# Moving the cross-half placement of the composed filter blocks from DMA to GpSimd copies, with its semaphore accounting

A Trainium2 kernel in raw Bass, reviewed for correctness before it was run.

## The reference

~~~python
import numpy as np
import jax
import jax.numpy as jnp
def _softmax(x, axis=-1):
    return jax.nn.softmax(x, axis=axis)
def _gelu(x):
    return jax.nn.gelu(x, approximate=True)
def _silu(x):
    return jax.nn.silu(x)
def _sigmoid(x):
    return jax.nn.sigmoid(x)
def _layernorm(x, axis=-1, eps=1e-05):
    m = jnp.mean(x, axis=axis, keepdims=True)
    v = jnp.var(x, axis=axis, keepdims=True)
    return (x - m) / jnp.sqrt(v + eps)
def _scatter_add(tgt, idx, src, axis=0):
    return tgt.at[idx].add(src)
def _segment_sum(src, seg, n):
    return jax.ops.segment_sum(src, seg, n)
kernel_name = 'mk_cond_resid_d1_seqx_r4_ac04f9'
def setup_inputs(seed: int=0):
    np.random.seed(seed)
    _w = jnp.asarray
    def _rec_inputs():
        import jax
        import jax.numpy as jnp
        _rk = jax.random.key(seed)
        x = -0.0003929 + 0.9999 * jax.random.normal(jax.random.fold_in(_rk, 1), (32, 64, 1024), jnp.float32)
        _lenS = 64 - jax.random.randint(jax.random.fold_in(_rk, 7), (32,), 0, max(1, 64 // 4) + 1, jnp.int32)
        _lenS2 = 64 - jax.random.randint(jax.random.fold_in(_rk, 8), (32,), 0, max(1, 64 // 4) + 1, jnp.int32)
        cond_512 = 0.00782532 + 1.00527 * jax.random.normal(jax.random.fold_in(_rk, 11), (32, 128), jnp.float32)
        return (x, cond_512)
    x, cond_512 = _rec_inputs()
    def _L0_cond_setup():
        import jax, jax.numpy as jnp
        from jax import lax
        import numpy as np
        CIN, COUT, K, STYLE_DIM = (64, 64, 3, 128)
        N_LAYERS = 4
        TYPES = ('same', 'upsample', 'same', 'downsample')
        SCALE = 1.0 / float(np.sqrt(CIN * K ** 2))
        EPS = 1e-08
        _BK = np.array([1.0, 3.0, 3.0, 1.0], dtype=np.float32)
        BLUR_K = _BK / _BK.sum()
        def _blur(x, kern, pad):
            B, C, _ = x.shape
            xp = jnp.pad(x, ((0, 0), (0, 0), (pad[0], pad[1])))
            w = jnp.broadcast_to(kern.astype(x.dtype)[None, None, :], (C, 1, kern.shape[0]))
            return lax.conv_general_dilated(xp, w, (1,), 'VALID', feature_group_count=C, dimension_numbers=('NCH', 'OIH', 'NCH'))
        def _conv_same(x, w):
            p = (K - 1) // 2
            return lax.conv_general_dilated(x[None], w, (1,), [(p, p)], dimension_numbers=('NCH', 'OIH', 'NCH'))[0]
        def _conv_down(x, w):
            return lax.conv_general_dilated(x[None], w, (2,), 'VALID', dimension_numbers=('NCH', 'OIH', 'NCH'))[0]
        def _conv_up(x, w_t):
            return lax.conv_transpose(x[None], w_t, (2,), 'VALID', dimension_numbers=('NCH', 'IOH', 'NCH'), transpose_kernel=True)[0]
        def _layer(x, style, w, b, mw, mb, typ):
            s = style @ mw.T + mb
            weight = SCALE * w * s[:, None, :, None]
            demod = lax.rsqrt(jnp.sum(weight * weight, axis=(2, 3)) + EPS)
            weight = weight * demod[:, :, None, None]
            blur_k = jnp.asarray(BLUR_K)
            if typ == 'same':
                out = jax.vmap(_conv_same)(x, weight) + b[None, :, None]
            elif typ == 'upsample':
                out = jax.vmap(_conv_up)(x, weight.transpose(0, 2, 1, 3)) + b[None, :, None]
                out = _blur(out, 2.0 * blur_k, (1, 1))
            elif typ == 'downsample':
                xb = _blur(x, blur_k, (2, 2))
                out = jax.vmap(_conv_down)(xb, weight) + b[None, :, None]
            else:
                raise NotImplementedError(typ)
            return out
        key = jax.random.key(seed)
        ks = jax.random.split(key, 6)
        B, L = (16, 1024)
        return {'x': jax.random.normal(ks[0], (B, CIN, L), dtype=jnp.float32), 'style': jax.random.normal(ks[1], (B, STYLE_DIM), dtype=jnp.float32), 'weights': jax.random.normal(ks[2], (N_LAYERS, COUT, CIN, K), dtype=jnp.float32), 'biases': jax.random.normal(ks[3], (N_LAYERS, COUT), dtype=jnp.float32) * 0.1, 'mod_w': jax.random.normal(ks[4], (N_LAYERS, CIN, STYLE_DIM), dtype=jnp.float32) / np.sqrt(STYLE_DIM), 'mod_b': 1.0 + 0.1 * jax.random.normal(ks[5], (N_LAYERS, CIN), dtype=jnp.float32)}
    _L0_cond_all = _L0_cond_setup()
    _L0_cond_in = {k: v for k, v in _L0_cond_all.items() if k in ('weights', 'biases', 'mod_w', 'mod_b')}
    del _L0_cond_all
    return {'x': x, 'cond_512': cond_512, 'L0_cond_weights': _L0_cond_in['weights'], 'L0_cond_biases': _L0_cond_in['biases'], 'L0_cond_mod_w': _L0_cond_in['mod_w'], 'L0_cond_mod_b': _L0_cond_in['mod_b']}
def reference(x, cond_512, L0_cond_weights, L0_cond_biases, L0_cond_mod_w, L0_cond_mod_b):
    import jax
    import jax.numpy as jnp
    def _L0_cond_ref(x, style, weights, biases, mod_w, mod_b):
        import jax, jax.numpy as jnp
        from jax import lax
        import numpy as np
        CIN, COUT, K, STYLE_DIM = (64, 64, 3, 128)
        N_LAYERS = 4
        TYPES = ('same', 'upsample', 'same', 'downsample')
        SCALE = 1.0 / float(np.sqrt(CIN * K ** 2))
        EPS = 1e-08
        _BK = np.array([1.0, 3.0, 3.0, 1.0], dtype=np.float32)
        BLUR_K = _BK / _BK.sum()
        def _blur(x, kern, pad):
            B, C, _ = x.shape
            xp = jnp.pad(x, ((0, 0), (0, 0), (pad[0], pad[1])))
            w = jnp.broadcast_to(kern.astype(x.dtype)[None, None, :], (C, 1, kern.shape[0]))
            return lax.conv_general_dilated(xp, w, (1,), 'VALID', feature_group_count=C, dimension_numbers=('NCH', 'OIH', 'NCH'))
        def _conv_same(x, w):
            p = (K - 1) // 2
            return lax.conv_general_dilated(x[None], w, (1,), [(p, p)], dimension_numbers=('NCH', 'OIH', 'NCH'))[0]
        def _conv_down(x, w):
            return lax.conv_general_dilated(x[None], w, (2,), 'VALID', dimension_numbers=('NCH', 'OIH', 'NCH'))[0]
        def _conv_up(x, w_t):
            return lax.conv_transpose(x[None], w_t, (2,), 'VALID', dimension_numbers=('NCH', 'IOH', 'NCH'), transpose_kernel=True)[0]
        def _layer(x, style, w, b, mw, mb, typ):
            s = style @ mw.T + mb
            weight = SCALE * w * s[:, None, :, None]
            demod = lax.rsqrt(jnp.sum(weight * weight, axis=(2, 3)) + EPS)
            weight = weight * demod[:, :, None, None]
            blur_k = jnp.asarray(BLUR_K)
            if typ == 'same':
                out = jax.vmap(_conv_same)(x, weight) + b[None, :, None]
            elif typ == 'upsample':
                out = jax.vmap(_conv_up)(x, weight.transpose(0, 2, 1, 3)) + b[None, :, None]
                out = _blur(out, 2.0 * blur_k, (1, 1))
            elif typ == 'downsample':
                xb = _blur(x, blur_k, (2, 2))
                out = jax.vmap(_conv_down)(xb, weight) + b[None, :, None]
            else:
                raise NotImplementedError(typ)
            return out
        out = x
        for i, typ in enumerate(TYPES):
            out = _layer(out, style, weights[i], biases[i], mod_w[i], mod_b[i], typ)
        return out
    x = x + _L0_cond_ref(x, cond_512, L0_cond_weights, L0_cond_biases, L0_cond_mod_w, L0_cond_mod_b)
    return x
_drawn_inputs = setup_inputs
def setup_inputs(seed=0):
    import zlib
    import numpy as np
    out = dict(_drawn_inputs(seed))
    spreads = {}
    factors = {}
    for name, (base, spread) in spreads.items():
        noise = np.random.default_rng([zlib.crc32(name.encode()), seed]).standard_normal(out[name].shape)
        drawn = base * np.exp(spread * noise) if base else spread * noise
        out[name] = jnp.asarray(drawn.astype(out[name].dtype))
    for name, factor in factors.items():
        out[name] = (out[name] * factor).astype(out[name].dtype)
    return out
~~~

## The kernel before

This version passed the check below.

~~~python
from contextlib import ExitStack
import concourse.bass as bass
from concourse import mybir
F32 = mybir.dt.float32
ACT = mybir.ActivationFunctionType
ALU = mybir.AluOpType
AX_X = mybir.AxisListType.X
P = 128
BLUR = (1, 3, 3, 1)
BLURS = (1, 6, 15, 20, 15, 6, 1)
V_S0, V_A0, V_B0, V_E1, V_E2, V_D3, V_SB1, V_SB2, NVEC = range(9)
W_S0, W_D3, W_C, NPV = range(4)
def modulated_conv_kernel(nc, x, cond, weights, biases, mod_w, mod_b, out):
    B, C, L = x.shape
    LAYERS, _, _, K = weights.shape
    STYLE = cond.shape[1]
    PAIRS = B // 2
    SCALE2 = 1.0 / (C * K * K)
    SCALE = float(SCALE2 ** 0.5)
    EPS = 1e-8
    BP = B + 2
    NR, NA, NF, NH = 3, 2, 5, 7
    EDGE = 3
    XW = L + 6
    NO, NE = 258, 259
    NM = 255
    BASE = 508
    NX, NO_T = 4, 4
    ctx = ExitStack()
    with ctx:
        def sb(name, shape, dt=F32):
            return ctx.enter_context(nc.sbuf_tensor(name, shape, dt))
        def ps(name, shape):
            return ctx.enter_context(nc.psum_tensor(name, shape, F32))
        def sem(name):
            return ctx.enter_context(nc.semaphore(name))
        def bufs(make, name, n, *a):
            return [make(f"{name}{s}", *a) for s in range(n)]
        ident = sb("ident", [P, P])
        wn = sb("wn", [C, LAYERS, C, K])
        mwn = sb("mwn", [P, 2, STYLE])
        cn = sb("cn", [B, STYLE])
        bn = sb("bn", [LAYERS, 2, C])
        biases2 = sb("biases2", [P, 2, LAYERS])
        mbias, bias = biases2[:, 0], biases2[:, 1]
        mwT = sb("mwT", [P, LAYERS, 2, C])
        cT = sb("cT", [P, B])
        style = sb("style", [P, LAYERS, B])
        style2 = sb("style2", [P, LAYERS, B])
        wsq = sb("wsq", [C, LAYERS, C, K])
        wsum = sb("wsum", [C, LAYERS, C])
        wsumT = sb("wsumT", [C, LAYERS, 2, C])
        dt_ = sb("dt_", [P, LAYERS, B])
        dq = sb("dq", [P, LAYERS, B])
        dr = sb("dr", [P, LAYERS, B])
        da = sb("da", [P, LAYERS, B])
        dm = sb("dm", [P, LAYERS, B])
        vec = sb("vec", [P, NVEC, BP])
        pvec = sb("pvec", [P, NPV, PAIRS])
        coef = sb("coef", [C, len(BLURS) + len(BLUR), 1])
        prod = sb("prod", [C, K, len(BLURS), C])
        blur1 = sb("blur1", [C, 2 * NF, C])
        blur = sb("blur", [C, 2, 6, C])
        F_st = sb("F_st", [P, NF, C])
        V_st = sb("V_st", [P, 2, P])
        G_mv = sb("G_mv", [P, NA, C])
        w0T = sb("w0T", [P, K, C])
        sqrt_warm = sb("sqrt_warm", [P, 1])
        y_st = sb("y_st", [P, 6, C])
        z_st = sb("z_st", [P, 3, P])
        o_st = sb("o_st", [P, 3, C])
        xe = sb("xe", [C, 2, B, 8])
        xse = sb("xse", [C, 2, B, 8])
        x0e = sb("x0e", [P, 2, B, 7])
        ye = sb("ye", [P, 2, B, 6])
        ze = sb("ze", [P, 2, B, 5])
        yc = sb("yc", [P, B])
        zc = sb("zc", [P, B])
        oc = sb("oc", [P, B])
        oe = sb("oe", [C, B, 2, EDGE])
        oep = sb("oep", [P, PAIRS, 2, EDGE])
        xin = bufs(sb, "xin", NX, [P, XW])
        w0s = bufs(sb, "w0s", 2, [P, K, C])
        u = [bufs(sb, f"u{s}_", 2, [P, 3, 260]) for s in range(2)]
        A_sb = sb("A_sb", [P, NA, 2, C])
        R_sb = bufs(sb, "R_sb", 2, [P, NR, C])
        Hw = bufs(sb, "Hw", 2, [P, 2, NH + 3, C])
        t_sb = bufs(sb, "t_sb", 2, [P, 2, NM])
        r_sb = bufs(sb, "r_sb", 2, [P, 2, 2, NM])
        ot = bufs(sb, "ot", NO_T, [P, L])
        p_m2 = ps("p_m2", [P, 2, 512])
        p_m13 = ps("p_m13", [P, 2, 2, 256])
        p_lo = ps("p_lo", [P, 2, 512])
        p_le = ps("p_le", [P, 2, 512])
        p_R, p_H = p_le[:, 0], p_le[:, 1]
        padded = sem("padded")
        zeroed = sem("zeroed")
        ident_made = sem("ident_made")
        w_loaded = sem("w_loaded")
        mw_loaded = sem("mw_loaded")
        cond_loaded = sem("cond_loaded")
        mb_loaded = sem("mb_loaded")
        b_loaded = sem("b_loaded")
        e_loaded = sem("e_loaded")
        x_loaded = bufs(sem, "x_loaded", NX)
        put = {n: sem(f"put_{n}") for n in ("styleT", "w0T", "w2T", "wsumT", "mbias", "bias", "style", "demod",
                                            "GT", "FT", "oT", "x0e", "ye", "ze", "oe", "yc", "zc", "oc")}
        coef_made = sem("coef_made")
        blur_step = sem("blur_step")
        blurred = {n: sem(f"blurred_{n}") for n in ("1_twice", "3", "1")}
        copied = {n: sem(f"copied_{n}") for n in ("styleT", "wsumT", "w0T", "G_mv", "V_st", "F_st", "w2T", "o_st")}
        made = {n: sem(f"made_{n}") for n in ("wsum", "style2", "dt", "s0", "bias", "vec", "y_st", "D3",
                                              "zc", "xse", "x0e", "ye", "ze", "yc", "c", "oe", "oep")}
        dve_step = sem("dve_step")
        act_step = sem("act_step")
        sqrt_done = sem("sqrt_done")
        w0s_made = sem("w0s_made")
        lo_done = sem("lo_done")
        le_done = sem("le_done")
        uo_made = sem("uo_made")
        ud_made = sem("ud_made")
        A_made = sem("A_made")
        R_done = sem("R_done")
        R_evac = sem("R_evac")
        H_done = sem("H_done")
        H_evac = sem("H_evac")
        H_sums = sem("H_sums")
        H_placed = bufs(sem, "H_placed", 2)
        m2_done = sem("m2_done")
        m13_done = sem("m13_done")
        t_made = sem("t_made")
        r_made = sem("r_made")
        out_made = sem("out_made")
        edge_put = sem("edge_put")
        stored = bufs(sem, "stored", NO_T)
        def wait(eng, s, value):
            if value > 0:
                eng.wait_ge(s, value)
        def col(v, n):
            return vec[:, v, n:n + 1]
        def pcol(v, p):
            return pvec[:, v, p:p + 1]
        block = ctx.enter_context(nc.Block())
        @block.gpsimd
        def _(pool):
            pool.memset(ident[:], 0.0).then_inc(zeroed, 1)
            pool.wait_ge(zeroed, 1)
            pool.affine_select(out=ident[:], in_=ident[:], compare_op=ALU.not_equal, fill=1.0, base=0,
                               pattern=[[-1, P]], channel_multiplier=1).then_inc(ident_made, 1)
            for j, v in enumerate(BLURS + BLUR):
                pool.memset(coef[:, j], float(v)).then_inc(coef_made, 1)
            for t in (blur1, blur, z_st, xe, x0e, ye, ze):
                pool.memset(t[:], 0.0).then_inc(zeroed, 1)
            pool.wait_ge(zeroed, 8)
            pool.wait_ge(w_loaded, 16)
            pool.wait_ge(coef_made, len(BLURS + BLUR))
            n_step = 0
            for dst, layer, j0, n, name in ((blur1[:], 1, 0, len(BLURS), "1_twice"),
                                            (blur[:, 1], 3, len(BLURS), len(BLUR), "3"),
                                            (blur[:, 0], 1, len(BLURS), len(BLUR), "1")):
                for k in range(K):
                    pool.tensor_tensor(prod[:, k, 0:n], wn[:, layer, :, k].unsqueeze(1).to_broadcast([C, n, C]),
                                       coef[:, j0:j0 + n].to_broadcast([C, n, C]), ALU.mult).then_inc(blur_step, 1)
                    n_step += 1
                for k in range(K):
                    pool.wait_ge(blur_step, n_step)
                    pool.tensor_tensor(dst[:, k:k + n], dst[:, k:k + n], prod[:, k, 0:n], ALU.add)\
                        .then_inc(blurred[name] if k == K - 1 else blur_step, 1)
                    n_step += k < K - 1
                pool.wait_ge(blurred[name], 1)
                if name == "1_twice":
                    pool.wait_ge(made["s0"], 1)
                    pool.wait_ge(e_loaded, 32)
                    for side in range(2):
                        pool.tensor_tensor(xse[:, side], xe[:, side],
                                           vec[0:C, V_S0, 0:B].unsqueeze(2).to_broadcast([C, B, 8]), ALU.mult)\
                            .then_inc(made["xse"], 1)
            pool.wait_ge(made["oep"], 2)
            for p in range(PAIRS):
                wait(pool, stored[p % NO_T], 16 * (p // NO_T))
                ends = ot[p % NO_T][:]
                ends = bass.AP(ends.tensor, ends.offset, [list(ends.ap[0]), [L - EDGE, 2], [1, EDGE]])
                pool.tensor_copy(ends, oep[:, p]).then_inc(edge_put, 1)
        @block.sync
        def _(sp):
            sp.dma_start(wn[:], weights.rearrange("l o i k -> o l i k")).then_inc(w_loaded, 16)
            sp.dma_start(mwn[:], mod_w.rearrange("(t l) c s -> (l c) t s", t=2)).then_inc(mw_loaded, 16)
            sp.dma_start(cn[:], cond).then_inc(cond_loaded, 16)
            sp.dma_start(bn[:, 0, :], mod_b).then_inc(mb_loaded, 16)
            sp.dma_start(bn[:, 1, :], biases).then_inc(b_loaded, 16)
            def load(p):
                wait(sp, le_done, p - NX + 1)
                wait(sp, r_made, p - NX + 1)
                sp.dma_start(xin[p % NX][:, 1:1 + L], x[2 * p:2 * p + 2].rearrange("a c l -> (a c) l"))\
                    .then_inc(x_loaded[p % NX], 16)
            def place_H(p):
                w = Hw[p % 2]
                sp.wait_ge(H_sums, p + 1)
                sp.wait_ge(H_evac, p + 1)
                sp.dma_start(w[C:P, 1], w[0:C, 0]).then_inc(H_placed[p % 2], 16)
                sp.dma_start(w[0:C, 1], w[C:P, 0]).then_inc(H_placed[p % 2], 16)
            def store(p):
                sp.wait_ge(out_made, 2 * (p + 1))
                sp.wait_ge(edge_put, p + 1)
                sp.dma_start(out[2 * p:2 * p + 2].rearrange("a c l -> (a c) l"), ot[p % NO_T][:])\
                    .then_inc(stored[p % NO_T], 16)
            sp.wait_ge(padded, NX)
            load(0)
            load(1)
            sp.wait_ge(zeroed, 5)
            sp.dma_start(xe[:, 0, :, 1:8], x[:, :, 0:7].rearrange("b c n -> c b n")).then_inc(e_loaded, 16)
            sp.dma_start(xe[:, 1, :, 0:7], x[:, :, L - 7:L].rearrange("b c n -> c b n")).then_inc(e_loaded, 16)
            load(2)
            load(3)
            place_H(0)
            place_H(1)
            for p in range(PAIRS):
                if p + 4 < PAIRS:
                    load(p + 4)
                if p > 0:
                    store(p - 1)
                if p + 2 < PAIRS:
                    place_H(p + 2)
            store(PAIRS - 1)
            for s in range(NO_T):
                sp.wait_ge(stored[s], 16 * (PAIRS // NO_T))
        @block.tensor
        def _(pe):
            def taps_transposed(l, c0):
                for k in range(K):
                    for h in range(2):
                        ins = pe.matmul(p_m13[h * C:(h + 1) * C, 0, c0 // 256, c0 % 256 + k * C:c0 % 256 + (k + 1) * C],
                                        wn[:, l, :, k], ident[0:C, 0:C], start=True, stop=True)
                return ins
            def biases_down(j, bank):
                for h in range(2):
                    ins = pe.matmul(bank[h * C:(h + 1) * C, 0:LAYERS], bn[:, j, :], ident[0:LAYERS, 0:LAYERS],
                                    start=True, stop=True)
                return ins
            pe.wait_ge(ident_made, 1)
            pe.wait_ge(w_loaded, 16)
            taps_transposed(0, 0).then_inc(put["w0T"], 1)
            pe.wait_ge(mw_loaded, 16)
            pe.wait_ge(cond_loaded, 16)
            for t in range(2):
                pe.transpose(p_m2[:, 0, t * P:(t + 1) * P], mwn[:, t, :], ident[:])
            pe.transpose(p_m2[:, 0, 2 * P:2 * P + B], cn[:], ident[0:B, 0:B]).then_inc(put["styleT"], 1)
            pe.wait_ge(mb_loaded, 16)
            biases_down(0, p_le[:, 0]).then_inc(put["mbias"], 1)
            pe.wait_ge(b_loaded, 16)
            biases_down(1, p_le[:, 1]).then_inc(put["bias"], 1)
            pe.wait_ge(made["wsum"], 1)
            for l in range(LAYERS):
                ins = pe.transpose(p_lo[0:C, 0, l * C:(l + 1) * C], wsum[:, l, :], ident[0:C, 0:C])
            ins.then_inc(put["wsumT"], 1)
            pe.wait_ge(copied["styleT"], 1)
            for l in range(LAYERS):
                ins = pe.matmul(p_m2[:, 1, l * B:(l + 1) * B], mwT[:, l].rearrange("p a c -> p (a c)"), cT[:],
                                start=True, stop=True)
            ins.then_inc(put["style"], 1)
            pe.wait_ge(zeroed, 2)
            for h, blk, k in ((0, 0, 2), (1, 0, None), (0, 1, 0), (1, 1, 1)):
                ins = pe.matmul(p_m13[h * C:(h + 1) * C, 1, 0, blk * C:(blk + 1) * C], wn[:, 3, :, 0 if k is None else k],
                                blur1[:, 2 * NF - 1] if k is None else ident[0:C, 0:C], start=True, stop=True)
            ins.then_inc(put["GT"], 1)
            pe.wait_ge(copied["wsumT"], 1)
            pe.wait_ge(made["style2"], 1)
            for l in range(LAYERS):
                ins = pe.matmul(p_m2[:, 0, l * B:(l + 1) * B], wsumT[:, l].rearrange("p a c -> p (a c)"),
                                style2[0:C, l, :], start=True, stop=True)
            ins.then_inc(put["demod"], 1)
            def layer0(p, bank, n, first, done):
                for k in range(K):
                    for s in range(2):
                        rows = slice(s * C, (s + 1) * C)
                        for h in range(2):
                            i0 = h * BASE + first + k
                            ins = pe.matmul(bank[h * C:(h + 1) * C, s, 0:n], w0s[p % 2][rows, k, :],
                                            xin[p % NX][rows, i0:i0 + 2 * n - 1:2], start=(k == 0),
                                            stop=(k == K - 1), skip_group_check=True)
                ins.then_inc(done, 1)
            def layer0_odd(p):
                pe.wait_ge(w0s_made, p + 1)
                pe.wait_ge(x_loaded[p % NX], 16 * (p // NX + 1))
                wait(pe, uo_made, 2 * p)
                layer0(p, p_lo, NO, 1, lo_done)
            def layer0_even(p):
                wait(pe, ud_made, 2 * p)
                wait(pe, R_evac, 2 * min(p + 1, PAIRS))
                wait(pe, H_evac, min(p + 1, PAIRS))
                wait(pe, H_sums, min(p + 1, PAIRS))
                layer0(p, p_le, NE, 0, le_done)
            def compose_R(p):
                pe.wait_ge(A_made, 2 * (p + 1))
                wait(pe, R_evac, 2 * p)
                pe.wait_ge(ud_made, 2 * max(p, 1))
                for st in range(2):
                    ins = pe.matmul(p_R[:, st * 2 * C:(st + NA) * 2 * C], V_st[:, st, :],
                                    A_sb[:].rearrange("p a s c -> p (a s c)"), start=(st == 0), stop=(st == 1),
                                    skip_group_check=True)
                ins.then_inc(R_done, 1)
            def compose_H(p):
                wait(pe, H_evac, p)
                wait(pe, H_sums, p)
                pe.wait_ge(R_evac, 2 * (p + 1))
                for c in range(NF):
                    for s in range(2):
                        ins = pe.matmul(p_H[s * C:(s + 1) * C, c * C:(c + NR) * C], F_st[:, c, :],
                                        R_sb[s][:].rearrange("p a c -> p (a c)"), start=(c == 0), stop=(c == NF - 1),
                                        skip_group_check=True)
                ins.then_inc(H_done, 1)
            def tap(p, h, s, blk):
                return Hw[p % 2][h * C:(h + 1) * C, 0 if h == s else 1, blk, :]
            def product(p, bank, j, blocks):
                for k, blk in enumerate(blocks):
                    for s in range(2):
                        for h in range(2):
                            ins = pe.matmul(bank(h)[s * C:(s + 1) * C], tap(p, h, s, blk),
                                            u[p % 2][s][h * C:(h + 1) * C, j, k:k + NM], start=(k == 0),
                                            stop=(k == len(blocks) - 1), skip_group_check=True)
                return ins
            def product_2(p):
                pe.wait_ge(H_placed[p % 2], 32 * (p // 2 + 1))
                pe.wait_ge(uo_made, 2 * (p + 1))
                wait(pe, t_made, p)
                product(p, lambda h: p_m2[:, h, 0:NM], 1, (7, 8, 9, 0)).then_inc(m2_done, 1)
            def product_1(p):
                pe.wait_ge(ud_made, 2 * (p + 1))
                wait(pe, out_made, 2 * p)
                product(p, lambda h: p_m13[:, h, 0, 0:NM], 0, (6, 4, 2, 0))
            def product_3(p):
                product(p, lambda h: p_m13[:, h, 1, 0:NM], 2, (5, 3, 1)).then_inc(m13_done, 1)
            pe.wait_ge(copied["w0T"], 1)
            layer0_odd(0)
            pe.wait_ge(made["bias"], 1)
            wait(pe, w0s_made, 1)
            layer0(0, p_le, NE, 0, le_done)
            pe.wait_ge(made["vec"], 1)
            pe.wait_ge(blurred["1_twice"], 1)
            for m in range(NF):
                ins = pe.transpose(p_m2[:, 1, m * C:(m + 1) * C],
                                   blur1[:, 2 * m:2 * m + 2, :].rearrange("p t i -> p (t i)"), ident[0:C, 0:C])
            ins.then_inc(put["FT"], 1)
            taps_transposed(2, 256).then_inc(put["w2T"], 1)
            pe.wait_ge(made["dt"], 1)
            for k in range(K):
                for h in range(2):
                    ins = pe.matmul(p_m2[h * C:(h + 1) * C, 0, 0:B], wn[:, 1, :, k], vec[0:C, V_B0, 0:B],
                                    start=(k == 0), stop=(k == K - 1), skip_group_check=True)
            ins.then_inc(put["yc"], 1)
            pe.wait_ge(copied["V_st"], 1)
            pe.wait_ge(ud_made, 2)
            compose_R(0)
            pe.wait_ge(copied["w2T"], 1)
            pe.wait_ge(made["yc"], 1)
            for k in range(3):
                ins = pe.matmul(p_m13[:, 0, 0, 0:B], z_st[:, k, :], yc[:], start=(k == 0), stop=(k == 2))
            ins.then_inc(put["zc"], 1)
            pe.wait_ge(copied["F_st"], 1)
            compose_H(0)
            pe.wait_ge(blurred["3"], 1)
            pe.wait_ge(copied["G_mv"], 1)
            for m in range(3):
                ins = pe.transpose(p_m13[:, 1, 0, m * C:(m + 1) * C],
                                   blur[:, 1, 2 * m:2 * m + 2, :].rearrange("p t i -> p (t i)"), ident[0:C, 0:C])
            ins.then_inc(put["oT"], 1)
            compose_R(1)
            pe.wait_ge(made["zc"], 1)
            pe.wait_ge(copied["o_st"], 1)
            for k in range(3):
                for h in range(2):
                    ins = pe.matmul(p_m13[h * C:(h + 1) * C, 1, 0, 0:B], o_st[:, k, :], zc[:], start=(k == 0),
                                    stop=(k == 2), skip_group_check=True)
            ins.then_inc(put["oc"], 1)
            compose_H(1)
            pe.wait_ge(zeroed, 8)
            p_e = p_m2[:, 0]
            def edge_x0():
                pe.wait_ge(made["xse"], 2)
                pe.wait_ge(made["yc"], 1)
                for k in range(K):
                    for side in range(2):
                        ins = pe.matmul(p_e[side * C:(side + 1) * C, 0:B * 6], w0T[0:C, k, :],
                                        xse[:, side, :, k:k + 6], start=(k == 0), stop=(k == K - 1),
                                        skip_group_check=True)
                ins.then_inc(put["x0e"], 1)
            def edge_y():
                pe.wait_ge(made["x0e"], 1)
                pe.wait_ge(made["y_st"], 1)
                for k, rows in ((0, P), (2, C)):
                    c = 4 - 2 * k
                    ins = pe.matmul(p_e[:, 0:2 * B * 5], y_st[0:rows, c:c + 2, :].rearrange("p a c -> p (a c)"),
                                    x0e[0:rows, :, :, k:k + 5], start=(k == 0), stop=(k == 2))
                ins.then_inc(put["ye"], 1)
            def edge_z():
                pe.wait_ge(made["ye"], 1)
                for k in range(3):
                    ins = pe.matmul(p_e[:, 0:2 * B * 4], z_st[:, k, :], ye[:, :, :, k:k + 4],
                                    start=(k == 0), stop=(k == 2))
                ins.then_inc(put["ze"], 1)
            def edge_out():
                pe.wait_ge(made["ze"], 1)
                for k in range(3):
                    for side in range(2):
                        ins = pe.matmul(p_e[side * C:(side + 1) * C, 0:B * EDGE], o_st[:, k, :],
                                        ze[:, side, :, k:k + EDGE], start=(k == 0), stop=(k == 2),
                                        skip_group_check=True)
                ins.then_inc(put["oe"], 1)
            edge_x0()
            for p in range(PAIRS):
                if p + 1 < PAIRS:
                    layer0_odd(p + 1)
                    layer0_even(p + 1)
                if p == 0:
                    pe.wait_ge(made["x0e"], 1)
                if p == 1:
                    pe.wait_ge(made["ze"], 1)
                if p == 2:
                    pe.wait_ge(made["oe"], 1)
                product_2(p)
                if p + 2 < PAIRS:
                    compose_R(p + 2)
                product_1(p)
                if p == 0:
                    pe.wait_ge(t_made, 1)
                    edge_y()
                if p == 1:
                    pe.wait_ge(t_made, 2)
                    edge_out()
                product_3(p)
                if p + 2 < PAIRS:
                    compose_H(p + 2)
                if p == 0:
                    edge_z()
        @block.scalar
        def _(act):
            def copy(o, a, signal=act_step):
                act.activation(o, a, ACT.Copy).then_inc(signal, 1)
            act.wait_ge(padded, 1)
            act.activation(sqrt_warm[:], xin[0][:, 0:1], ACT.Sqrt)
            act.wait_ge(put["w0T"], 1)
            copy(w0T[:], p_m13[:, 0, 0, 0:3 * C].rearrange("p (k c) -> p k c", c=C), copied["w0T"])
            act.wait_ge(put["styleT"], 1)
            copy(cT[:], p_m2[:, 0, 2 * P:2 * P + B])
            for h in range(2):
                copy(mwT[:, :, h, :], p_m2[:, 0, 0:2 * P].rearrange("p (l c) -> p l c", c=C),
                     copied["styleT"] if h else act_step)
            act.wait_ge(put["wsumT"], 1)
            for h in range(2):
                copy(wsumT[:, :, h, :], p_lo[0:C, 0, 0:LAYERS * C].rearrange("p (l c) -> p l c", c=C),
                     copied["wsumT"] if h else act_step)
            act.wait_ge(put["GT"], 1)
            copy(G_mv[:], p_m13[:, 1, 0, 0:NA * C].rearrange("p (a c) -> p a c", c=C), copied["G_mv"])
            def scale_w0(p):
                wait(act, le_done, p - 1)
                act.activation(w0s[p % 2][:], w0T[:], ACT.Copy, scale=pcol(W_S0, p)).then_inc(w0s_made, 1)
            def make_A(p):
                wait(act, R_done, p)
                for s in range(2):
                    act.activation(A_sb[:, :, s], G_mv[:], ACT.Copy, scale=col(V_E2, p * 2 + s)).then_inc(A_made, 1)
            def evac_R(p):
                act.wait_ge(R_done, p + 1)
                wait(act, H_done, p)
                for s in range(2):
                    act.activation(R_sb[s][:], p_R[:, 0:NR * 2 * C].rearrange("p (a s c) -> p a s c", s=2, c=C)[:, :, s],
                                   ACT.Copy, scale=col(V_E1, p * 2 + s)).then_inc(R_evac, 1)
            def evac_odd(p):
                act.wait_ge(lo_done, p + 1)
                wait(act, m13_done, p - 1)
                for s in range(2):
                    act.activation(u[p % 2][s][:, 1, 0:NO], p_lo[:, s, 0:NO], ACT.Copy, scale=col(V_A0, p * 2 + s))\
                       .then_inc(uo_made, 1)
            def evac_H(p):
                act.wait_ge(H_done, p + 1)
                wait(act, m13_done, p - 1)
                wait(act, H_placed[p % 2], 32 * (p // 2))
                act.activation(Hw[p % 2][:, 0, 0:NH], p_H[:, 0:NH * C].rearrange("p (a c) -> p a c", c=C), ACT.Copy)\
                   .then_inc(H_evac, 1)
            def scale_2(p):
                act.wait_ge(m2_done, p + 1)
                wait(act, r_made, p - 1)
                act.activation(t_sb[p % 2][:], p_m2[:, :, 0:NM], ACT.Identity, scale=pcol(W_D3, p), bias=pcol(W_C, p))\
                   .then_inc(t_made, 1)
            act.wait_ge(copied["w0T"], 1)
            act.wait_ge(made["s0"], 1)
            scale_w0(0)
            scale_w0(1)
            act.wait_ge(w_loaded, 16)
            act.wait_ge(padded, NX + 2)
            V = [wn[:, 2, :, K - 1 - b] for b in range(K)]
            copy(V_st[0:C, 0, 0:C], V[0])
            copy(V_st[C:P, 0, 0:C], V[1])
            copy(V_st[C:P, 0, C:P], V[0])
            copy(V_st[0:C, 1, 0:C], V[2])
            copy(V_st[0:C, 1, C:P], V[1])
            copy(V_st[C:P, 1, C:P], V[2], copied["V_st"])
            act.wait_ge(made["dt"], 1)
            act.activation(dq[:], dt_[:], ACT.Sqrt).then_inc(sqrt_done, 1)
            act.wait_ge(made["vec"], 1)
            act.wait_ge(copied["G_mv"], 1)
            make_A(0)
            evac_odd(0)
            act.wait_ge(put["FT"], 1)
            act.activation(F_st[:], p_m2[:, 1, 0:NF * C].rearrange("p (a c) -> p a c", c=C), ACT.Copy,
                           scale=1.0 / 32).then_inc(copied["F_st"], 1)
            act.wait_ge(zeroed, 4)
            act.wait_ge(put["w2T"], 1)
            w2T = p_m13[:, 0, 1, 0:3 * C].rearrange("p (k c) -> p k c", c=C)
            copy(z_st[C:P, 0, 0:C], w2T[C:P, 0])
            copy(z_st[0:C, 1, 0:C], w2T[0:C, 1])
            copy(z_st[0:C, 1, C:P], w2T[0:C, 0])
            copy(z_st[C:P, 1, 0:C], w2T[C:P, 2])
            copy(z_st[C:P, 1, C:P], w2T[C:P, 1])
            copy(z_st[0:C, 2, C:P], w2T[0:C, 2], copied["w2T"])
            evac_R(0)
            make_A(1)
            evac_H(0)
            act.wait_ge(put["oT"], 1)
            act.activation(o_st[:], p_m13[:, 1, 0, 0:3 * C].rearrange("p (a c) -> p a c", c=C), ACT.Copy,
                           scale=0.125).then_inc(copied["o_st"], 1)
            evac_R(1)
            make_A(2)
            evac_H(1)
            for p in range(PAIRS):
                if p + 1 < PAIRS:
                    evac_odd(p + 1)
                if p + 2 < PAIRS:
                    scale_w0(p + 2)
                if p == 0:
                    act.wait_ge(made["c"], 2)
                scale_2(p)
                if p + 2 < PAIRS:
                    evac_R(p + 2)
                if p + 3 < PAIRS:
                    make_A(p + 3)
                if p + 2 < PAIRS:
                    evac_H(p + 2)
        @block.vector
        def _(dve):
            n_step = [0]
            last = [None]
            def step(ins, name=None):
                if name:
                    ins.then_inc(made[name], 1)
                    last[0] = (made[name], 1)
                else:
                    n_step[0] += 1
                    ins.then_inc(dve_step, 1)
                    last[0] = (dve_step, n_step[0])
            def then():
                dve.wait_ge(*last[0])
            def tt(o, a, b, op, name=None):
                step(dve.tensor_tensor(o, a, b, op), name)
            def ts(o, a, s1, s2=None, op0=ALU.mult, op1=ALU.bypass, name=None):
                if s2 is None:
                    step(dve.tensor_scalar(o, a, s1, None, op0), name)
                else:
                    step(dve.tensor_scalar(o, a, s1, s2, op0, op1), name)
            def stt(o, a, s1, b, op0, op1, name=None):
                step(dve.scalar_tensor_tensor(out=o, in0=a, scalar=s1, in1=b, op0=op0, op1=op1), name)
            for b in range(NX):
                dve.memset(xin[b][:, 0:1], 0.0)
                dve.memset(xin[b][:, 1 + L:XW], 0.0).then_inc(padded, 1)
            for t in (vec, V_st):
                dve.memset(t[:], 0.0).then_inc(padded, 1)
            dve.wait_ge(w_loaded, 16)
            tt(wsq[:], wn[:], wn[:], ALU.mult)
            then()
            step(dve.tensor_reduce(wsum[:], wsq[:], AX_X, ALU.add), "wsum")
            dve.wait_ge(put["mbias"], 1)
            ts(mbias, p_le[:, 0, 0:LAYERS], 1.0)
            then()
            dve.wait_ge(put["bias"], 1)
            ts(bias, p_le[:, 1, 0:LAYERS], 1.0, name="bias")
            dve.wait_ge(put["style"], 1)
            dve.wait_ge(padded, NX + 1)
            tt(style[:], p_m2[:, 1, 0:LAYERS * B].rearrange("p (l b) -> p l b", b=B),
               mbias.unsqueeze(2).to_broadcast([P, LAYERS, B]), ALU.add)
            then()
            ts(pvec[0:C, W_S0], style[0:C, 0, 0:B:2], 1.0)
            ts(pvec[C:P, W_S0], style[C:P, 0, 1:B:2], 1.0)
            ts(vec[:, V_S0, 0:B], style[:, 0, :], 1.0, name="s0")
            tt(style2[:], style[:], style[:], ALU.mult, "style2")
            def make_diffs(p):
                for s in range(2):
                    dve.wait_ge(le_done, p + 1)
                    dve.wait_ge(uo_made, 2 * p + s + 1)
                    wait(dve, m13_done, p - 1)
                    even = p_le[:, s, 0:NO]
                    even = bass.AP(even.tensor, even.offset, [list(even.ap[0]), [1, 2], [1, NO]])
                    dve.scalar_tensor_tensor(out=u[p % 2][s][:, 0:3:2, 0:NO], in0=even, scalar=col(V_A0, p * 2 + s),
                                             in1=u[p % 2][s][:, 1, 0:NO].unsqueeze(1).to_broadcast([P, 2, NO]),
                                             op0=ALU.mult, op1=ALU.subtract).then_inc(ud_made, 1)
            def sum_taps(p):
                dve.wait_ge(H_evac, p + 1)
                w = Hw[p % 2]
                even = p_H[:, 2 * C:8 * C].rearrange("p (a t c) -> p a t c", t=2, c=C)[:, :, 0]
                dve.tensor_tensor(w[:, 0, 9:6:-1], even, w[:, 0, 1:6:2], ALU.add).then_inc(H_sums, 1)
            def add_x(p):
                dve.wait_ge(t_made, p + 1)
                wait(dve, out_made, 2 * (p - 1))
                xs = xin[p % NX][:, EDGE + 1:]
                xs = bass.AP(xs.tensor, xs.offset, [list(xs.ap[0]), [BASE, 2], [2, NM], [1, 2]])
                dve.tensor_tensor(r_sb[p % 2][:].rearrange("p h a m -> p h m a"), xs,
                                  t_sb[p % 2][:].unsqueeze(3).to_broadcast([P, 2, NM, 2]), ALU.add).then_inc(r_made, 1)
            def finish(p):
                dve.wait_ge(m13_done, p + 1)
                dve.wait_ge(r_made, p + 1)
                wait(dve, stored[p % NO_T], 16 * (p // NO_T))
                for h in range(2):
                    n0 = EDGE + h * BASE
                    o = ot[p % NO_T][:, n0 + 2 * h:n0 + 2 * NM].rearrange("p (m a) -> p a m", a=2)
                    dve.scalar_tensor_tensor(out=o, in0=p_m13[:, h, :, h:NM], scalar=pcol(W_D3, p),
                                             in1=r_sb[p % 2][:, h, :, h:NM], op0=ALU.mult, op1=ALU.add)\
                       .then_inc(out_made, 1)
            dve.wait_ge(put["demod"], 1)
            ts(dt_[:], p_m2[:, 0, 0:LAYERS * B].rearrange("p (l b) -> p l b", b=B), SCALE2, EPS,
               ALU.mult, ALU.add, "dt")
            dve.wait_ge(sqrt_done, 1)
            step(dve.reciprocal(dr[:], dq[:]))
            then()
            tt(da[:], dr[:], dr[:], ALU.mult)
            then()
            tt(da[:], da[:], dt_[:], ALU.mult)
            then()
            ts(da[:], da[:], -0.5 * SCALE, 1.5 * SCALE, ALU.mult, ALU.add)
            then()
            tt(dm[:], dr[:], da[:], ALU.mult)
            then()
            tt(vec[:, V_E2, 0:B], style[:, 3, :], dm[:, 2, :], ALU.mult)
            tt(vec[:, V_E1, 0:B], style[:, 2, :], style[:, 1, :], ALU.mult)
            tt(vec[:, V_A0, 0:B], dm[:, 1, :], dm[:, 0, :], ALU.mult)
            ts(vec[:, V_B0, 0:B], dm[:, 1, :], bias[:, 0:1], name="vec")
            ts(vec[:, V_D3, 0:B], dm[:, 3, :], 1.0)
            ts(pvec[0:C, W_D3], dm[0:C, 3, 0:B:2], 1.0)
            ts(pvec[C:P, W_D3], dm[C:P, 3, 1:B:2], 1.0)
            ts(vec[:, V_SB1, 0:B], style[:, 2, :], bias[:, 1:2])
            ts(vec[:, V_SB2, 0:B], style[:, 3, :], bias[:, 2:3])
            then()
            make_diffs(0)
            dve.wait_ge(put["yc"], 1)
            tt(yc[:], p_m2[:, 0, 0:B], vec[:, V_E1, 0:B], ALU.mult)
            then()
            stt(yc[:], vec[:, V_SB1, 0:B], 2.0, yc[:], ALU.mult, ALU.add, "yc")
            dve.wait_ge(put["zc"], 1)
            tt(zc[:], p_m13[:, 0, 0, 0:B], vec[:, V_E2, 0:B], ALU.mult)
            then()
            tt(zc[:], zc[:], vec[:, V_SB2, 0:B], ALU.add, "zc")
            sum_taps(0)
            def bc(v, rows, width):
                return vec[rows, v, 0:B].unsqueeze(2).to_broadcast([rows.stop - rows.start, B, width])
            lo, all_ = slice(0, C), slice(0, P)
            dve.wait_ge(put["oc"], 1)
            tt(oc[:], p_m13[:, 1, 0, 0:B], vec[:, V_D3, 0:B], ALU.mult)
            then()
            for s in range(2):
                rows = slice(s * C, (s + 1) * C)
                ts(pvec[rows, W_C], oc[rows, s:B:2], bias[rows, 3:4], op0=ALU.add, name="c")
            sum_taps(1)
            dve.wait_ge(blurred["1"], 1)
            ts(y_st[0:C], blur[:, 0], 0.25)
            ts(y_st[C:P, 2:6], blur[:, 0, 0:4], 0.25, name="y_st")
            dve.wait_ge(zeroed, 8)
            def edge(dst, src, rows, width, scale, offset, name, times=1.0):
                d = [dst[:, side, :, 1 - side:1 - side + width] for side in range(2)]
                for side in range(2):
                    tt(d[side], src(side, width), bc(scale, rows, width), ALU.mult)
                then()
                for side in range(2):
                    stt(d[side], bc(offset, rows, width), times, d[side], ALU.mult, ALU.add,
                        name if side and name else None)
            def one_after_the_other(side, width):
                return p_m2[:, 0, side * B * width:(side + 1) * B * width].rearrange("p (b n) -> p b n", n=width)
            def one_below_the_other(side, width):
                return p_m2[side * C:(side + 1) * C, 0, 0:B * width].rearrange("p (b n) -> p b n", n=width)
            def edge_x0():
                dve.wait_ge(put["x0e"], 1)
                edge(x0e[0:C], one_below_the_other, lo, 6, V_A0, V_B0, None)
                then()
                ts(x0e[C:P, :, :, 0:6], x0e[0:C, :, :, 1:7], 1.0, name="x0e")
            def edge_y():
                dve.wait_ge(put["ye"], 1)
                edge(ye, one_after_the_other, all_, 5, V_E1, V_SB1, None, 2.0)
                then()
                stt(ye[0:C, 0, :, 1], vec[0:C, V_SB1, 0:B], -0.25, ye[0:C, 0, :, 1], ALU.mult, ALU.add)
                stt(ye[C:P, 1, :, 4], vec[C:P, V_SB1, 0:B], -0.25, ye[C:P, 1, :, 4], ALU.mult, ALU.add, "ye")
            def edge_z():
                dve.wait_ge(put["ze"], 1)
                edge(ze, one_after_the_other, all_, 4, V_E2, V_SB2, "ze")
            def edge_out():
                dve.wait_ge(put["oe"], 1)
                for op in range(3):
                    for side in range(2):
                        d = oe[:, :, side, :]
                        if op == 0:
                            tt(d, one_below_the_other(side, EDGE), bc(V_D3, lo, EDGE), ALU.mult)
                        elif op == 1:
                            ts(d, d, bias[0:C, 3:4], op0=ALU.add)
                        else:
                            first = 4 if side else 1
                            tt(d, d, xe[:, side, :, first:first + EDGE], ALU.add, "oe" if side else None)
                    then()
                for s in range(2):
                    ts(oep[s * C:(s + 1) * C], oe[:, s:B:2], 1.0, name="oep")
            edge_x0()
            for p in range(PAIRS):
                if p + 1 < PAIRS:
                    make_diffs(p + 1)
                add_x(p)
                if p == 0:
                    edge_y()
                if p == 1:
                    edge_out()
                finish(p)
                if p + 2 < PAIRS:
                    sum_taps(p + 2)
                if p == 0:
                    edge_z()
_INS = ["x", "cond_512", "L0_cond_weights", "L0_cond_biases", "L0_cond_mod_w", "L0_cond_mod_b"]
def kernel(**inputs):
    import numpy as _np
    import concourse.bacc as _bacc
    from concourse import mybir as _mybir
    from concourse.bass_utils import run_bass_kernel_spmd as _run
    nc = _bacc.Bacc("TRN2", target_bir_lowering=False, num_devices=1)
    arrays, args = {}, []
    for name in _INS:
        a = _np.ascontiguousarray(inputs[name])
        arrays[f"in_{name}_dram"] = a
        args.append(nc.dram_tensor(f"in_{name}_dram", a.shape, _mybir.dt.from_np(a.dtype), kind="ExternalInput").ap())
    shape = inputs["x"].shape
    args.append(nc.dram_tensor("out_0_dram", shape, _mybir.dt.float32, kind="ExternalOutput").ap())
    modulated_conv_kernel(nc, *args)
    r = _run(nc, [arrays], core_ids=[0])
    return r.results[0]["out_0_dram"]
~~~

## The change

Each pair's composed taps in `Hw` are needed in a second copy with the two 64-partition halves exchanged, so that both row halves of the array can serve both samples. The change replaces the two SBUF-to-SBUF DMAs per pair on the sync queue with two GpSimd `tensor_copy` instructions, avoiding the fixed DMA completion cost and leaving the sync queue to loads and stores. One semaphore `H_placed`, counting two per pair, replaces two semaphores that counted 32 per use. GpSimd places the first three pairs before it needs the edge results, then places pair `p + 3` after writing the edge columns of pair `p`.

~~~diff
--- before.py
+++ after.py
@@ -124,9 +124,9 @@
         R_evac = sem("R_evac")
         H_done = sem("H_done")
         H_evac = sem("H_evac")
         H_sums = sem("H_sums")
-        H_placed = bufs(sem, "H_placed", 2)
+        H_placed = sem("H_placed")
         m2_done = sem("m2_done")
         m13_done = sem("m13_done")
         t_made = sem("t_made")
         r_made = sem("r_made")
@@ -174,14 +174,28 @@
                     for side in range(2):
                         pool.tensor_tensor(xse[:, side], xe[:, side],
                                            vec[0:C, V_S0, 0:B].unsqueeze(2).to_broadcast([C, B, 8]), ALU.mult)\
                             .then_inc(made["xse"], 1)
+            def place_H(p):
+                w = Hw[p % 2]
+                pool.wait_ge(H_sums, p + 1)
+                pool.wait_ge(H_evac, p + 1)
+                wait(pool, m13_done, p - 1)
+                pool.tensor_copy(w[C:P, 1], w[0:C, 0]).then_inc(H_placed, 1)
+                pool.wait_ge(H_placed, 2 * p + 1)
+                pool.tensor_copy(w[0:C, 1], w[C:P, 0]).then_inc(H_placed, 1)
+                pool.wait_ge(H_placed, 2 * (p + 1))
+            for p in range(3):
+                place_H(p)
             pool.wait_ge(made["oep"], 2)
             for p in range(PAIRS):
                 wait(pool, stored[p % NO_T], 16 * (p // NO_T))
                 ends = ot[p % NO_T][:]
                 ends = bass.AP(ends.tensor, ends.offset, [list(ends.ap[0]), [L - EDGE, 2], [1, EDGE]])
                 pool.tensor_copy(ends, oep[:, p]).then_inc(edge_put, 1)
+                pool.wait_ge(edge_put, p + 1)
+                if p + 3 < PAIRS:
+                    place_H(p + 3)
         @block.sync
         def _(sp):
             sp.dma_start(wn[:], weights.rearrange("l o i k -> o l i k")).then_inc(w_loaded, 16)
             sp.dma_start(mwn[:], mod_w.rearrange("(t l) c s -> (l c) t s", t=2)).then_inc(mw_loaded, 16)
@@ -192,14 +206,8 @@
                 wait(sp, le_done, p - NX + 1)
                 wait(sp, r_made, p - NX + 1)
                 sp.dma_start(xin[p % NX][:, 1:1 + L], x[2 * p:2 * p + 2].rearrange("a c l -> (a c) l"))\
                     .then_inc(x_loaded[p % NX], 16)
-            def place_H(p):
-                w = Hw[p % 2]
-                sp.wait_ge(H_sums, p + 1)
-                sp.wait_ge(H_evac, p + 1)
-                sp.dma_start(w[C:P, 1], w[0:C, 0]).then_inc(H_placed[p % 2], 16)
-                sp.dma_start(w[0:C, 1], w[C:P, 0]).then_inc(H_placed[p % 2], 16)
             def store(p):
                 sp.wait_ge(out_made, 2 * (p + 1))
                 sp.wait_ge(edge_put, p + 1)
                 sp.dma_start(out[2 * p:2 * p + 2].rearrange("a c l -> (a c) l"), ot[p % NO_T][:])\
@@ -211,17 +219,13 @@
             sp.dma_start(xe[:, 0, :, 1:8], x[:, :, 0:7].rearrange("b c n -> c b n")).then_inc(e_loaded, 16)
             sp.dma_start(xe[:, 1, :, 0:7], x[:, :, L - 7:L].rearrange("b c n -> c b n")).then_inc(e_loaded, 16)
             load(2)
             load(3)
-            place_H(0)
-            place_H(1)
             for p in range(PAIRS):
                 if p + 4 < PAIRS:
                     load(p + 4)
                 if p > 0:
                     store(p - 1)
-                if p + 2 < PAIRS:
-                    place_H(p + 2)
             store(PAIRS - 1)
             for s in range(NO_T):
                 sp.wait_ge(stored[s], 16 * (PAIRS // NO_T))
         @block.tensor
@@ -319,9 +323,9 @@
                                             u[p % 2][s][h * C:(h + 1) * C, j, k:k + NM], start=(k == 0),
                                             stop=(k == len(blocks) - 1), skip_group_check=True)
                 return ins
             def product_2(p):
-                pe.wait_ge(H_placed[p % 2], 32 * (p // 2 + 1))
+                pe.wait_ge(H_placed, 2 * (p + 1))
                 pe.wait_ge(uo_made, 2 * (p + 1))
                 wait(pe, t_made, p)
                 product(p, lambda h: p_m2[:, h, 0:NM], 1, (7, 8, 9, 0)).then_inc(m2_done, 1)
             def product_1(p):
@@ -472,9 +476,9 @@
                        .then_inc(uo_made, 1)
             def evac_H(p):
                 act.wait_ge(H_done, p + 1)
                 wait(act, m13_done, p - 1)
-                wait(act, H_placed[p % 2], 32 * (p // 2))
+                wait(act, H_placed, 2 * (p - 1))
                 act.activation(Hw[p % 2][:, 0, 0:NH], p_H[:, 0:NH * C].rearrange("p (a c) -> p a c", c=C), ACT.Copy)\
                    .then_inc(H_evac, 1)
             def scale_2(p):
                 act.wait_ge(m2_done, p + 1)
~~~

## The check

The check is the build for the chip, then a run in the instruction-level simulator with its race detector on. The run must end, and the outputs must be finite and agree with the reference within bounds. The ways it can end:

A. it passes
B. a data race: two accesses to the same memory (SBUF, PSUM or DRAM) that nothing orders, a PSUM bank conflict among them
C. a semaphore race: a wait that different increments can meet, or an increment or clear that is not ordered with a wait and can change what the wait sees
D. deadlock or hang: instructions wait on each other for ever, whether the build finds the cycle, the simulator stops, or the run times out
E. NaN or inf turns up in an output or on the way
F. wrong values: finite, but they differ from the reference by more than the check allows
G. a read of memory that was never written or still holds another tile's data, or an access out of bounds
H. the build refuses the kernel: no space, an operand or instruction that the hardware rules do not allow, or a check of the builder such as low-precision accumulation
I. the chip stops the program with an error

## The review, before the run

With B = 32, PAIRS is 16 and `Hw` has two buffers of [128, 2, 10, 64].

**Deadlock from the new GpSimd order (highest risk).** GpSimd now runs `place_H(0..2)`, waits `made["oep"] >= 2`, then alternates ends(p) and `place_H(p + 3)`.
- `oep` comes from DVE trip 1. It needs PE `edge_out` in trip 1, hence `product_2(1)` with `H_placed >= 4`. Placement 1 precedes the `oep` wait.
- `place_H(2)` also precedes that wait. It needs `H_sums` 3, `H_evac` 3 and `m13_done` 1. `sum_taps(2)` and `evac_H(2)` belong to trip 0, and `evac_H(2)` needs `H_placed >= 2`, which is placement 0. None of these needs `oep`.
- PE trip 3 needs `H_placed >= 8`, which is `place_H(3)`. That follows ends(0), which needs only `oep`, since its `stored` wait is zero.
- In general, ends(p) needs store(p-4), which needs `edge_put >= p-3` and finish(p-4). `place_H(p+3)` needs `sum_taps(p+3)`, which follows finish(p+1). finish(p+1) needs store(p-3), which needs `edge_put >= p-2`, and `product_2(p+1)`, which needs placement p+1. Both are already done.
- The last placement, 15, falls in trip 12. Trips 13 to 15 write ends only. No cycle found.

**`Hw` half 1.** GpSimd writes it and PE reads it.
- RAW: `pe.wait_ge(H_placed, 2 * (p + 1))`. Pair p raises the count from 2p to 2p+2.
- WAR against product(p-2): `wait(pool, m13_done, p - 1)`. `product_3` is the last of the three on PE, so the count covers all of them.

**`Hw` half 0.** ACT writes blocks 0–6 and DVE writes blocks 9, 8, 7, so all ten copied blocks are initialised.
- GpSimd reads after `H_sums >= p + 1` and `H_evac >= p + 1`.
- ACT's overwrite two pairs later waits `H_placed` at `2 * (p - 1)`, exactly the count after placement p-2: 2 for p = 2 and 28 for p = 15.
- DVE's overwrite in `sum_taps(p)` waits `H_evac >= p + 1`, so it inherits ACT's wait.
- PE's reads of half 0 are ordered through GpSimd's two waits.

**Semaphore races.** Only GpSimd increments `H_placed`, and it waits after each copy (`2 * p + 1`, then `2 * (p + 1)`). No two increments are in flight together. `edge_put` is also incremented only by GpSimd and is now waited on after each use. All old `H_placed[p % 2]` uses are gone.

**Order formerly inherited from the sync queue.** The DMA placements used to carry load and store waits into PE and ACT. Every other hazard keeps its own wait:
- `p_m2` by `t_made`, and `p_m13` by `out_made`.
- `t_sb` by `r_made`, and `w0s` by `le_done`.
- `R_sb` by `H_done`, and `u` by `m13_done`.
- `xin` reloads by `le_done` and `r_made`.

**GpSimd copying between halves (least trusted place).** `pool.tensor_copy(w[C:P, 1], w[0:C, 0])` reads partitions 0–63 and writes 64–127. ACT already does this shift into `V_st[C:P, 0, 0:C]`, and DVE does it into `x0e[C:P]`. Earlier GpSimd code never shifts partitions.
- Both operands start at 0 or 64 and span 64 partitions. They have equal shape [64, 10, 64], are fp32 and lie in SBUF.
- "GPSIMD Engine Reference" in the Trainium skill warns that consecutive Pool instructions are not a barrier between cores. Here neither copy reads what the other wrote, and semaphore waits separate them anyway.
- The shift is the one operand form the earlier code does not prove on this engine.

**Other points.**
- ends(p) writes columns 0–2 and 1021–1023 of `ot`; `finish` writes 3–1020. They are disjoint.
- An fp32 copy leaves the values unchanged.
- The SBUF layout is unchanged, and there is one semaphore fewer.
- PSUM traffic and its waits are untouched, and GpSimd touches no PSUM.

Chances: A 0.87, B 0.03, C 0.01, D 0.03, E 0.005, F 0.02, G 0.005, H 0.025, I 0.005.

Forecast: A

## The result

The version passed the check. It also gave the right result on a Trainium2 chip.

## An earlier try

An earlier version of this change failed with a data race:

~~~text
RaceCondition: Serialization hazard (Pool instruction with Q7 core 0 reading SBUF partitions 64-79 then Pool instruction with Q7 core 4 reading SBUF partitions 64-79): the earlier instruction is Pool instruction #51 and engine Pool is only synchronized with Pool instructions through #49 when the current instruction issues; two Q7 cores both reading, or both writing, the same 16 SBUF partitions at the same time can corrupt data and hang the Pool engine (seen on trn2 hardware). Make the Pool engine wait for the earlier instruction's completion before it issues the current one.
Earlier instruction:
I-124 :  PL TensorCopy out=[dt.float32@Hw0_set+640:[[1280, 64], [1, 640]]] in=[dt.float32@Hw0_set+81920:[[1280, 64], [1, 640]]]  update:S[H_placed]++1
Current instruction:
I-126 :  PL TensorCopy wait:S[made_oep]>=2 out=[dt.float32@ot0_set:[[1024, 128], [1021, 2], [1, 3]]] in=[dt.float32@oep_set:[[96, 128], [1, 6]]]  update:S[edge_put]++1
~~~

From that version to this one:

~~~diff
--- before.py
+++ after.py
@@ -181,7 +181,9 @@
                 pool.wait_ge(H_evac, p + 1)
                 wait(pool, m13_done, p - 1)
                 pool.tensor_copy(w[C:P, 1], w[0:C, 0]).then_inc(H_placed, 1)
+                pool.wait_ge(H_placed, 2 * p + 1)
                 pool.tensor_copy(w[0:C, 1], w[C:P, 0]).then_inc(H_placed, 1)
+                pool.wait_ge(H_placed, 2 * (p + 1))
             for p in range(3):
                 place_H(p)
             pool.wait_ge(made["oep"], 2)
@@ -190,6 +192,7 @@
                 ends = ot[p % NO_T][:]
                 ends = bass.AP(ends.tensor, ends.offset, [list(ends.ap[0]), [L - EDGE, 2], [1, EDGE]])
                 pool.tensor_copy(ends, oep[:, p]).then_inc(edge_put, 1)
+                pool.wait_ge(edge_put, p + 1)
                 if p + 3 < PAIRS:
                     place_H(p + 3)
         @block.sync
~~~

## Which parts matter

Each of these was run through the same check:

- the change without its part at lines 184 to 201 (from `@block.sync`) of the kernel before: deadlocked ("DeadlockException: Deadlock detected! / simulate(): machine quiescent with 15 timeline(s) still parked — deadlock: /   core 0 I-141: parked on SemWait { wait: SyncWait { sync_type: semaphore, id: 184, ant_name: Some("stored2"), wait_mode: sem_ge_imm, wait_value: Some(16), wait_reg: None }, receive_overhead_ns: 35 }")

## Why

**Pool against Pool.** This is where the earlier try failed. It had the same copies without three waits, and stopped with a "Serialization hazard". The earlier instruction reads `Hw0_set+81920`. With a row of 1280 elements that is partition 64, so it is the second copy of a placement. `place_H(0..2)` run before `made["oep"]` is awaited, and the last one on buffer 0 is `place_H(2)`. The current instruction carries the `made_oep` wait and touches `ot0`, so it is the edge copy of trip 0.

The two share no bytes: one reads `Hw`, the other `oep`. They share partitions 64–79. The cross-half copy has Q7 core 0 reading them, while the unshifted edge copy has core 4 reading them. The wait on `oep` did not help. It reaches back through `edge_out` to `product_2(1)`, which proves placement 1 complete, not placement 2.

The final version closes this with `pool.wait_ge(H_placed, 2 * (p + 1))` before the edge copy. The opposite seam is an edge copy followed by `place_H(p + 3)`. By the same core pairing (inferred), core 4 writes `ot` on partitions 64–79, then core 0 writes `Hw` there. `pool.wait_ge(edge_put, p + 1)` orders it. None of that placement's other waits implies that the edge copy of trip p is complete.

**Placements against PE.** Each placement adds two. `pe.wait_ge(H_placed, 2 * (p + 1))` therefore admits pair p only after both copies. A wait for `2 * p + 1` would let PE read rows 0–63 of half 1 while the second copy writes them (not run).

**Reuse of `Hw`.** `wait(act, H_placed, 2 * (p - 1))` makes ACT wait for the placement two pairs back. Had it said `2 * (p + 1)`, `evac_H(p)` would wait for placement p, which itself waits for `evac_H(p)` (not run). Half 1 is protected by `wait(pool, m13_done, p - 1)`. By the code, `H_evac` already carries that order, since `evac_H` has the same wait.

**No cycle, and every placement made.** Three placements stand before the `oep` wait, and `oep` needs only placements 0 and 1. With one ahead, placement 1 would stand behind `oep` while `oep` needs `product_2(1)` (not run).

The run without the part at lines 184 to 201 deadlocked. The result fits that part holding the inserted `place_H(p + 3)` along with the removal of the sync queue's `def place_H`. The calls on the sync queue stand at later lines and are still removed, so `H_placed` then stops at 6.
- PE stands at `product_2(3)`, waiting for 8, which nothing supplies.
- On the sync queue, `load(7)` stands before `store(2)` in trip 3 and waits `r_made >= 4`, which needs `product_2(3)`.
- On Pool, the edge copy of trip 6 stands after those of trips 0 to 5 and waits for `store(2)`. This matches the printed `stored2` wait for 16.

**Not settled.** The three added waits were not removed one at a time. By the inferred core pairing, the two copies of one placement do not read, or write, the same slice from different cores. The wait for `2 * p + 1` may therefore be unnecessary.

## On a chip

This version also gave the right result on a Trainium2 chip, so the cross-half Pool copy is settled for the run made. The tool message says the shared-slice hazard was seen on trn2 hardware, and the skill's GPSIMD page says that cores drift between consecutive Pool instructions. One right run does not cover every timing, and nothing shown gives the speed.

## The review in hindsight

The forecast was right. The deciding steps were the counts on `H_placed`, the trace of `oep` back to placement 1, and the note that Pool waits after each copy.

There is a gap in the reasoning on the least trusted place. The review wrote "Here neither copy reads what the other wrote, and semaphore waits separate them anyway". That is true of those two copies, but it treats the danger between Pool cores as a matter of stale data only, and pairs only the two copies of one placement. The pair that failed in the earlier try was a placement copy followed by the edge copy, both merely reading the same partitions in different tensors.

The review listed the `edge_put` wait only as a matter of increments, though nothing on Pool consumes the edge columns. A wait on Pool with no consumer there, beside copies that start at different partitions, was the sign in the code that it orders the cores. That two reads conflict is stated only by the tool message, so the text available could not fully give the rule.

The deadlock trace followed `store` but not the `load` in front of it on the sync queue. Followed through, that wait closes no cycle here. In the run with the part left out, it is what keeps `store(2)` from issuing.

## What to carry to other kernels

When a GpSimd copy moves data between partition ranges, compare it with the Pool instructions before and after it, not just the nearest, by 16-partition slices as well as by addresses. Two cores that both read, or both write, one slice need a completion wait or an explicit drain between the instructions, even when the tensors differ. A wait on another engine's semaphore helps only as far back as the Pool instruction it proves complete, so trace which one that is. When work moves to another queue, also count that every trip still has its producer.
